# A change to a kernel

A Trainium2 kernel in raw Bass. Each change is traced through the code before it is run; then its result is given, and at the end why.

## The inputs

From the reference program:

~~~python
kernel_name = 'mk_flamingo_gated_d2_seqx_r4_f5c8e8'
~~~

The reference program's inputs, by name, type and shape:

~~~text
x: float32 [4, 512, 256]
ctx_1024: float32 [4, 512, 256]
mask_BxS2_bk1: bool [4, 512]
mask_SxS2_fk1: float32 [512, 512]
g_xattn: float32 [2]
g_ffn: float32 [2]
L0_xattn_relative_bias: float32 [1, 16, 512, 512]
L0_xattn_Wq: float32 [256, 256]
L0_xattn_bq: float32 [256]
L0_xattn_Wk: float32 [256, 256]
L0_xattn_bk: float32 [256]
L0_xattn_Wv: float32 [256, 256]
L0_xattn_bv: float32 [256]
L0_xattn_Wo: float32 [256, 256]
L0_xattn_bo: float32 [256]
L0_ffn_Wp1: float32 [256, 128]
L0_ffn_bp1: float32 [128]
L0_ffn_Wp2: float32 [128, 8]
L0_ffn_bp2: float32 [8]
L0_ffn_W1: float32 [8, 256, 512]
L0_ffn_b1: float32 [8, 512]
L0_ffn_W2: float32 [8, 512, 256]
L0_ffn_b2: float32 [8, 256]
L0_ffn_Wo: float32 [256, 256]
L0_ffn_bo: float32 [256]
L1_xattn_Wq: float32 [256, 256]
L1_xattn_bq: float32 [256]
L1_xattn_Wk: float32 [256, 256]
L1_xattn_bk: float32 [256]
L1_xattn_Wv: float32 [256, 256]
L1_xattn_bv: float32 [256]
L1_xattn_Wo: float32 [256, 256]
L1_xattn_bo: float32 [256]
L1_ffn_gate_w: float32 [8, 256]
L1_ffn_experts_gate_up: float32 [8, 704, 256]
L1_ffn_experts_down: float32 [8, 256, 352]
L1_ffn_shared_gate_w: float32 [704, 256]
L1_ffn_shared_up_w: float32 [704, 256]
L1_ffn_shared_down_w: float32 [256, 704]
L1_ffn_shared_expert_gate_w: float32 [1, 256]
~~~

## The kernel

This version passes the check below. Parts that the changes do not touch are left out, as marked.

~~~python
from contextlib import ExitStack
import concourse.bass as bass
from concourse import mybir
ALU = mybir.AluOpType
ACT = mybir.ActivationFunctionType
F32 = mybir.dt.float32
BF16 = mybir.dt.bfloat16
U32 = mybir.dt.uint32
U8 = mybir.dt.uint8
I32 = mybir.dt.int32
P = 128
HP = P // 2
B, S, D = 4, 512, 256
H, DH = 16, 16
N = B * S
DC = D // P
TT = N // P
QT = S // P
E0, F0, NAV = 8, 512, 128
E1, I1, SI = 8, 352, 704
GW = P // B
HG = 4
VW = 32
SCALE = 1.0 / DH ** 0.5
DW = D + 4
# ... lines 26 to 33 stand in the diff
SLOT_TILES = -(-(2 * TT + E1 - 1) // 4) * 4
USED_TILES = 2 * TT + E1 - 1
LAST_STEP = USED_TILES - (SLOT_TILES - 4)
TAIL = SI - 5 * P
UP_COLS = 5 * P + 2 * TAIL
SHARED_COLS = [[(0, 0, 0, I1), (I1, 1, 0, 3 * P - I1), (UP_COLS, 0, I1, I1), (UP_COLS + I1, 1, I1, 3 * P - I1)],
               [(3 * P, 1, 3 * P - I1, SI - 3 * P), (UP_COLS + 3 * P, 1, 3 * P, 2 * P),
                (SI, 1, 2 * I1 - TAIL, TAIL)]]
SHARED_ROWS = [[(0, 0, 0, 0, P), (1, 0, 0, P, P), (2, 0, 0, 2 * P, I1 - 2 * P), (2, I1 - 2 * P, 1, 0, 3 * P - I1)],
               [(0, 0, 1, 3 * P - I1, P), (1, 0, 1, 4 * P - I1, P), (2, P - TAIL, 1, I1 - TAIL, TAIL)]]
SHARED_LOADS = [16 * (len(SHARED_COLS[h]) + len(SHARED_ROWS[h])) for h in range(2)]
def chunks(n):
    return [(a, min(P, n - a)) for a in range(0, n, P)]
def load_context(eng, w, a, layer, ld):
    L = f"L{layer}_xattn_"
    eng.dma_start(w.qk[:, 1, :, :], a[L + "Wk"].rearrange("(c p) n -> p c n", p=P)).then_inc(ld.k, 16)
    eng.dma_start(w.bqk[:, 1, :], a[L + "bk"]).then_inc(ld.k, 16)
    for b in range(B):
        eng.dma_start(w.cT[:, :, b * S:(b + 1) * S],
                      a["ctxT"].rearrange("(c p) n -> p c n", p=P)[:, :, b * S:(b + 1) * S]).then_inc(ld.ctx[b], 16)
def load_rest(eng, sb, w, at, a, layer, ld):
    L = f"L{layer}_xattn_"
    if layer == 0:
        eng.dma_start(w.m8[:, :], a["keymask"]).then_inc(ld.mask, 16)
        eng.dma_start(sb.rawg[:, 0:2], a["g_xattn"].partition_broadcast(P)).then_inc(ld.gates, 16)
        eng.dma_start(sb.rawg[:, 2:4], a["g_ffn"].partition_broadcast(P)).then_inc(ld.gates, 16)
    eng.dma_start(w.bqk[:, 0, :], a[L + "bq"]).then_inc(ld.q, 16)
    eng.dma_start(w.bv[:, :], a[L + "bv"].partition_broadcast(P)).then_inc(ld.v, 16)
    if layer == 0:
        for b in range(B):
            eng.dma_start(sb.x[:, QT * b:QT * (b + 1), :], a["x"][b].rearrange("(t p) d -> p t d", p=P)
                          ).then_inc(ld.x[b], 16)
    eng.dma_start(w.v[:, :, :], a[L + "Wv"].rearrange("(c p) n -> p c n", p=P)).then_inc(ld.v, 16)
    eng.dma_start(w.qk[:, 0, :, :], a[L + "Wq"].rearrange("(c p) n -> p c n", p=P)).then_inc(ld.q, 16)
    eng.dma_start(w.bo[:, :], a[L + "bo"].partition_broadcast(P)).then_inc(ld.o, 16)
    eng.dma_start(w.o[:, :, :], a[L + "Wo"].rearrange("(c p) n -> p c n", p=P)).then_inc(ld.o, 16)
    if layer == 0:
        for j in range(2):
            load_bias(eng, at, a["bias"], 0, j)
    else:
        eng.dma_start(at.bias[:, 0, :, :], a["mask"].rearrange("(t p) k -> p t k", p=P)).then_inc(ld.mask, 16)
def load_bias(eng, at, bias_dram, hg, j):
    src = bias_dram.rearrange("(g j) (t p) k -> g j p t k", j=HG, p=P)
    eng.dma_start(at.bias[:, j, :, :], src[bass.ds(hg, 1), j, :, :, :].rearrange("g p t k -> (g p) t k")
# ... lines 78 to 84 stand in the diff
            eng.dma_start(dst[rows, b % 2, :, :], src[bass.ds(hg, 1)].rearrange("g p j t -> (g p) j t")
                          ).then_inc(at.qk_loaded[b % 2], 16)
    if per_head_bias:
        eng.dma_start(at.ks[KS:KS + 1, b % 2, :, :],
                      dram.keymask[b:b + 1, :].unsqueeze(1).to_broadcast([1, HG, S])
                      ).then_inc(at.qk_loaded[b % 2], 16)
def projection_phase(nc, sem, sb, w, at, a, dram, layer, ld, tag):
    mask_kept, mask_stored = sem(tag + "mask_kept"), sem(tag + "mask_stored")
    consts, gates_ready, q_scaled = sem(tag + "consts"), sem(tag + "gates_ready"), sem(tag + "q_scaled")
    stats_done, mv_done, var_ready = sem(tag + "stats_done"), sem(tag + "mv_done"), sem(tag + "var_ready")
    std_ready, rstd_ready = sem(tag + "std_ready"), sem(tag + "rstd_ready")
    norm_done, turned, xT_kept = sem(tag + "norm_done"), sem(tag + "turned"), sem(tag + "xT_kept")
    proj_done, head_done = sem(tag + "proj_done"), sem(tag + "head_done")
    rest_done, mid_done, low_done = sem(tag + "rest_done"), sem(tag + "mid_done"), sem(tag + "low_done")
    stored = [sem(tag + f"stored{i}") for i in range(PARTS)]
    NK = DC * B
    at.stored, at.loaded_ahead = stored, 1
    at.next_stored = [(stored[DC], 48), (stored[(NK + 1) % PARTS], 48 * ((NK + 1) // PARTS + 1))]
    v_done, v_copied = sem(tag + "v_done"), sem(tag + "v_copied")
    NT = 2 * NK
    NV = TT // 2
    def place(n):
        if n < NK:
            return 1, n % DC, n // DC
        return 0, n % NK // B, n % B
    def part_rows(n, part):
        which, mo, b = place(n)
        return dram.qk[which, mo * H // 2:(mo + 1) * H // 2, part if which else 2 - part, :, b * S:(b + 1) * S]
    with nc.Block() as block:
        @block.sync
        def _(sp):
            if layer == 0:
                load_rest(sp, sb, w, at, a, layer, ld)
                sp.wait_ge(mask_kept, 1)
                sp.dma_start(dram.keymask, w.mf[:, :]).then_inc(mask_stored, 16)
            for n in range(NT):
                if n == NK + B:
                    sp.wait_ge(stored[0], 48 * (NK // PARTS + 1))
                    if layer == 0:
                        sp.wait_ge(mask_stored, 16)
                        sp.wait_ge(consts, 3)
                    load_qk(sp, at, dram, layer == 0, 0, 0)
                sp.wait_ge(mid_done, n + 1)
                sp.dma_start(part_rows(n, 1), sb.parts[:, n % PARTS, 1, :]).then_inc(stored[n % PARTS], 16)
                sp.wait_ge(low_done, n + 1)
                sp.dma_start(part_rows(n, 2), sb.parts[:, n % PARTS, 2, :]).then_inc(stored[n % PARTS], 16)
            sp.wait_ge(ld.o, 32)
        @block.gpsimd
        def _(pool):
            if layer == 0:
                nc.gpsimd.memset(sb.ident[:, :], 0.0).then_inc(consts, 1)
                pool.wait_ge(consts, 1)
                nc.gpsimd.affine_select(out=sb.ident[:, :], in_=sb.ident[:, :], compare_op=ALU.not_equal, fill=1.0,
                                        base=0, pattern=[[-1, P]], channel_multiplier=1).then_inc(consts, 1)
                pool.wait_ge(consts, 2)
                nc.gpsimd.memset(at.qs[KS:KS + 1, :, :, :], 1.0).then_inc(consts, 1)
                pool.wait_ge(consts, 3)
            else:
                pool.nop().then_inc(consts, 3)
            nc.gpsimd.memset(at.vq[:, :, :, :, :], 0.0).then_inc(consts, 1)
            pool.wait_ge(consts, 4)
            nc.gpsimd.memset(at.vq[:, :, :, :, DH:DH + 1], 1.0).then_inc(consts, 1)
            pool.wait_ge(consts, 5)
            for n in range(NT):
                pool.wait_ge(mid_done, n + 1)
                if n >= PARTS:
                    pool.wait_ge(stored[n % PARTS], 48 * (n // PARTS))
                nc.gpsimd.tensor_tensor(sb.parts[:, n % PARTS, 2, :], sb.rest[:, n % 4, :], sb.parts[:, n % PARTS, 1, :],
                                        ALU.subtract).then_inc(low_done, 1)
        @block.tensor
        def _(pe):
            def project_v(v):
                if v == 0:
                    pe.wait_ge(ld.v, 32)
                if v >= NV // 2:
                    pe.wait_ge(xT_kept, 3 + (v - NV // 2) // 2)
                for i in range(2):
                    t = 2 * v + i
                    for c in range(DC):
                        last = nc.tensor.matmul(sb.ps[:, 4 + v % 4, i * D:(i + 1) * D],
# ... lines 165 to 180 left out
            def project(n):
                which, mo, b = place(n)
# ... lines 183 to 211 left out
        def _(act):
# ... lines 213 to 218 left out
            def head(n):
                which, mo, b = place(n)
# ... lines 221 to 240 left out
            head(NK)
            head(NK + 1)
            keep_x(2)
            keep_x(3)
            for n in range(NK + 2, NT):
                head(n)
                if layer == 0 and n == NT - 1:
                    for j in range(2, HG):
                        load_bias(act, at, a["bias"], 0, j)
            nc.scalar.activation(sb.warm[:, 1:2], sb.ident[:, 0:1], ACT.Exp)
        @block.vector
        def _(dve):
            def cut_parts(n):
                which, mo, b = place(n)
                dve.wait_ge(head_done, n + 1)
                if n >= 4:
                    dve.wait_ge(low_done, n - 3)
                nc.vector.scalar_tensor_tensor(sb.rest[:, n % 4, :], sb.ps[:, n % 4, :], w.bqk[:, which, mo:mo + 1],
                                               sb.parts[:, n % PARTS, 0, :], ALU.add, ALU.subtract).then_inc(rest_done, 1)
                dve.wait_ge(rest_done, n + 1)
                if n >= PARTS:
                    dve.wait_ge(stored[n % PARTS], 48 * (n // PARTS))
                nc.vector.tensor_copy(sb.parts[:, n % PARTS, 1, :], sb.rest[:, n % 4, :]).then_inc(mid_done, 1)
            def keep_v(v):
                dve.wait_ge(v_done, v + 1)
                nc.vector.tensor_tensor(
                    sb.v[:, 2 * v:2 * v + 2, :], sb.ps[:, 4 + v % 4, :].rearrange("p (a d) -> p a d", a=2),
                    w.bv[:, :].unsqueeze(1).to_broadcast([P, 2, D]), ALU.add).then_inc(v_copied, 1)
            def statistics(b):
                if layer == 0:
                    dve.wait_ge(ld.x[b], 16)
                for t in range(QT * b, QT * b + QT):
                    nc.vector.bn_stats(sb.stats[:, t, :], sb.x[:, t, :]).then_inc(stats_done, 1)
            def normalise(b):
                for t in range(QT * b, QT * b + QT):
                    nc.vector.tensor_scalar(sb.tok[:, t, 0:D], sb.x[:, t, :], sb.mv[:, t, 0:1], sb.rstd[:, t:t + 1],
                                            ALU.subtract, ALU.mult).then_inc(norm_done, 1)
            late = 0 if layer == 0 else 2
            for b in range(B):
                if b >= late:
                    cut_parts(b - late)
                statistics(b)
            for n in range(B - late, 4):
                cut_parts(n)
            for t in range(TT):
                dve.wait_ge(stats_done, t + 1)
                nc.vector.bn_aggr(sb.mv[:, t, :], sb.stats[:, t, :]).then_inc(mv_done, 1)
            dve.wait_ge(mv_done, TT)
            nc.vector.tensor_scalar(sb.rstd[:, :], sb.mv[:, :, 1], EPS, None, ALU.add).then_inc(var_ready, 1)
            if layer == 0:
                dve.wait_ge(ld.mask, 16)
                nc.vector.tensor_scalar(w.mf[:, :], w.m8[:, :].bitcast(U8), 1.0, -NEG, ALU.subtract, ALU.mult).then_inc(mask_kept, 1)
                dve.wait_ge(gates_ready, 1)
                nc.vector.tensor_scalar(sb.gate03[:, :], sb.gates[:, 2:3], 0.3, None, ALU.mult)
            dve.wait_ge(ld.q, 32)
            nc.vector.tensor_scalar(w.bqk[:, 0, :], w.bqk[:, 0, :], SCALE, None, ALU.mult).then_inc(q_scaled, 1)
            nc.vector.tensor_scalar(w.qk[:, 0, :, :], w.qk[:, 0, :, :], SCALE, None, ALU.mult).then_inc(q_scaled, 1)
            dve.wait_ge(std_ready, 1)
            nc.vector.reciprocal(sb.rstd[:, :], sb.std[:, :]).then_inc(rstd_ready, 1)
            dve.wait_ge(rstd_ready, 1)
            normalise(0)
            cut_parts(4)
            keep_v(0)
            keep_v(1)
            normalise(1)
            cut_parts(5)
            keep_v(2)
            keep_v(3)
            normalise(2)
            cut_parts(6)
            normalise(3)
            cut_parts(7)
            for n in range(NK, NT):
                cut_parts(n)
            if layer == 1:
                dve.wait_ge(ld.mask, 16)
                nc.vector.tensor_scalar(at.bias[:, 0, :, :], at.bias[:, 0, :, :], MASK_C, None, ALU.mult)
            dve.wait_ge(ld.o, 32)
            nc.vector.tensor_scalar(w.bo[:, :], w.bo[:, :], sb.gates[:, layer:layer + 1], None, ALU.mult)
            for v in range(NV // 2, NV):
# ... lines 321 to 327 stand in the diff
    biased = sem(tag + "biased")
    less_max = sem(tag + "less_max")
    pool_less_max = sem(tag + "pool_less_max")
    turned = sem(tag + "turned")
    exp0, exp1 = sem(tag + "exp0"), sem(tag + "exp1")
    v_ready = sem(tag + "v_ready")
    av_done = sem(tag + "av_done")
    out_kept = sem(tag + "out_kept")
    out_turned = sem(tag + "out_turned")
    sums_ready = sem(tag + "sums_ready")
    out_done = sem(tag + "out_done")
    granted = sem(tag + "granted")
    GROUPS = H // HG
    M = HG * B
    def groups(eng, body):
        for hg in range(GROUPS):
            body(hg, hg == 0, hg == GROUPS - 1)
    def before(hg, b):
        return (hg, b - 1) if b else (hg - 1, B - 1)
    ring = []
    for u in range(GROUPS * M * QT):
        ring.append((biased, u + 1 + 2))
        g, at_tile = divmod(u - 9, 16)
        if at_tile == 0 and g >= 2:
            ring.append((out_done, g - 2 + 1 + 1))
    ring += [(out_done, GROUPS * B - 1 + 1), (out_done, GROUPS * B + 1)]
# ... lines 354 to 360 stand in the diff
        return (0, 1, 7)[place % 3]
    def slot(b, j):
        return j + HG * (b % 2) if j < HG - 1 else j
    with nc.Block() as block:
        @block.sync
        def _(sp):
            def zero_slots(hg):
                sp.wait_ge(at.zeros_ready, 2)
                rows = slice(hg * SLOT_TILES // GROUPS, (hg + 1) * SLOT_TILES // GROUPS)
                dst = dram.xs.rearrange("(r p) d -> p r d", p=P)[:, rows, :]
                sp.dma_start(dst[:, :, 0:D], sb.zeros[:, :].unsqueeze(1).to_broadcast([P, SLOT_TILES // GROUPS, D])
                             ).then_inc(zeroed, 16)
                sp.dma_start(dst[:, :, D:DW], sb.spare[:, rows, :].bitcast(F32)).then_inc(zeroed, 16)
            def body(hg, first, last):
                for parts_stored, count in at.next_stored if first else ():
                    sp.wait_ge(parts_stored, count)
                for b in range(at.loaded_ahead if first else 1, B):
                    sp.wait_ge(scores_done, (hg * 4 + b) * 16 + 16)
                    load_qk(sp, at, dram, per_head_bias, hg, b)
                    for i in range(PARTS) if first and b == 1 else ():
                        sp.wait_ge(at.stored[i], STORED)
                    if zeroed is not None and b == 2:
                        zero_slots(hg)
                if not last:
                    sp.wait_ge(scores_done, (hg * 4 + 4) * 16 + 16)
                    load_qk(sp, at, dram, per_head_bias, hg + 1, 0)
                    for j in range(HG if per_head_bias else 0):
                        sp.wait_ge(biased, hg * 64 + 4 * (M - HG + j) + 4 + 2)
                        load_bias(sp, at, bias_dram, hg + 1, j)
            groups(sp, body)
# ... lines 391 to 406 stand in the diff
                for kt in range(QT):
                    if kt % 2 == 0:
                        pe.wait_ge(exp1 if kt else exp0, hg * M + m + 1)
                    for qt in range(QT):
                        for r in range(2):
                            rows, col = slice(r * HP, (r + 1) * HP), (kt % 2 * QT + qt) * HP
                            last = nc.tensor.transpose(sb.ps[:, 2 + kt // 2 * 2 + r, col:col + HP],
                                                       at.s[m % 4][rows, qt, kt * P:(kt + 1) * P],
                                                       sb.ident[rows, rows])
                    if kt % 2 == 1:
                        last.then_inc(turned, 1)
            def values(hg, b, kt):
                pe.wait_ge(exp1 if kt >= 2 else exp0, hg * M + HG * b + HG + 1)
                if kt == 0:
                    pe.wait_ge(v_ready, hg * B + b + 1)
                    pe.wait_ge(out_kept, hg * B + b + 1)
                for j in range(HG):
                    pair = at.pT[:, slot(b, j), kt // 2 * 2:kt // 2 * 2 + 2, :].rearrange(
                        "p r (k t s) -> p k t r s", k=2, t=QT)
                    last = nc.tensor.matmul(sb.ps[VW * j:VW * (j + 1), 6, :], at.vq[:, b % 2, kt, j, :],
                                            pair[:, kt % 2, :, :, :], start=(kt == 0), stop=(kt == QT - 1))
                if kt == QT - 1:
                    last.then_inc(av_done, 1)
            def turn_out(hg, b):
                pe.wait_ge(out_kept, hg * B + b + 2)
                place = out_place[hg * B + b]
                pe.wait_ge(*ring[place - 3])
                for qt in range(QT):
# ... lines 435 to 442 stand in the diff
                    ahead = not (last and m + 2 >= M)
# ... lines 444 to 455 stand in the diff
                        values(hg, B - 1, kt)
                    turn_out(hg, B - 1)
            groups(pe, body)
        @block.vector
        def _(dve):
            dve.nop().then_inc(biased, 2)
            dve.nop().then_inc(out_done, 1)
            def add_bias(hg, m, qts):
                b, j = m % M // HG, m % HG
                for qt in qts:
                    u = 4 * m + qt + 1
                    if per_head_bias and b == 0 and qt == 0:
                        dve.wait_ge(bias_loaded[j], (hg + (m // M + 1)) * 16)
                    dve.wait_ge(scores_done, hg * 64 + (u + 32))
                    if qt == 0:
                        dve.wait_ge(turned, (hg * M + m) * 2 + 2)
                    dve.sem_inc(granted, 1)
                    nc.vector.tensor_tensor_reduce(
                        at.s[m % 4][:, qt, :], sb.ps[:, ring_bank(tile_place[u - 1 + hg * 64]), :], at.bias[:, j if per_head_bias else 0, qt, :],
                        -1.0, 3.0e38, ALU.add, ALU.min, at.nmax[:, m % 4, qt:qt + 1]).then_inc(biased, 1)
            def turned_out(hg, b):
                return sb.ps[:, ring_bank(out_place[hg * B + b]), :].rearrange("p (t j w) -> p t j w", t=QT, j=HG)
            def invert_sums(hg, b):
                dve.wait_ge(out_turned, hg * B + b + 2)
                dve.wait_ge(out_done, hg * B + b + 1)
                nc.vector.reciprocal(at.rsum[:, :, :], turned_out(hg, b)[:, :, :, DH]).then_inc(sums_ready, 1)
            def normalise(hg, b):
                dve.wait_ge(sums_ready, hg * B + b + 1)
                dst = sb.tok[:, b * QT:(b + 1) * QT, 0:D].rearrange("p t (g f) -> p g t f", g=GROUPS)
                nc.vector.tensor_tensor(
                    dst[:, bass.ds(hg, 1), :, :].rearrange("p g t (j d) -> p (g t) j d", j=HG),
                    turned_out(hg, b)[:, :, :, 0:DH], at.rsum[:, :, :].unsqueeze(3).to_broadcast([P, QT, HG, DH]),
                    ALU.mult).then_inc(out_done, 1)
            add_bias(0, 0, range(QT))
            add_bias(0, 1, range(QT))
            def body(hg, first, last):
                for m in range(M):
                    b, j = m // HG, m % HG
                    ahead = not (last and m + 2 >= M)
                    if ahead:
                        add_bias(hg, m + 2, (0, 1))
                    if j == 0 and not (first and b < 2):
                        invert_sums(*before(*before(hg, b)))
                        normalise(*before(*before(hg, b)))
                    if ahead:
                        add_bias(hg, m + 2, (2, 3))
                if last:
                    invert_sums(hg, B - 2)
                    normalise(hg, B - 2)
                    invert_sums(hg, B - 1)
                    normalise(hg, B - 1)
            groups(dve, body)
        @block.scalar
        def _(act):
            act.nop().then_inc(exp0, 1)
            act.nop().then_inc(exp1, 1)
            act.nop().then_inc(out_kept, 1)
            def subtract_max(hg, m, qts):
                for qt in qts:
                    act.wait_ge(biased, hg * 64 + 4 * m + qt + 1 + 2)
                    s = at.s[m % 4][:, qt, :]
                    nc.scalar.activation(s, s, ACT.Identity, bias=at.nmax[:, m % 4, qt:qt + 1],
                                         scale=-1.0).then_inc(less_max, 1)
            def exps(hg, m, half, done):
                act.wait_ge(turned, (hg * M + m) * 2 + half + 1 + 8)
                nc.scalar.activation(at.pT[:, slot(m // HG, m % HG), 2 * half:2 * half + 2, :],
                                     sb.ps[:, 2 + 2 * half:4 + 2 * half, :], ACT.Exp).then_inc(done, 1)
            def keep_out(hg, b):
                act.wait_ge(av_done, hg * B + b + 1 + 2)
                act.wait_ge(out_turned, hg * B + b + 1)
                nc.scalar.activation(at.oT[:, :], sb.ps[:, 6, :], ACT.Copy).then_inc(out_kept, 1)
            subtract_max(0, 0, range(act_tiles(0)))
            for i in range(PARTS):
                act.wait_ge(at.stored[i], STORED)
            def body(hg, first, last):
                for m in range(M):
                    b, j = m // HG, m % HG
                    if j == 3 and not (first and b == 0):
                        keep_out(*before(hg, b))
                    if first and m == 0:
                        subtract_max(0, 1, range(act_tiles(1)))
# ... lines 537 to 543 stand in the diff
        @block.gpsimd
        def _(pool):
            pool.nop().then_inc(turned, 8)
            pool.nop().then_inc(av_done, 2)
            pool.nop().then_inc(out_turned, 1)
            def subtract_max(hg, m, qts):
                for qt in qts:
                    pool.wait_ge(biased, hg * 64 + 4 * m + qt + 1 + 2)
                    s = at.s[m % 4][:, qt, :]
                    nc.gpsimd.tensor_tensor(s, at.nmax[:, m % 4, qt:qt + 1].to_broadcast([P, S]), s,
                                            ALU.subtract).then_inc(pool_less_max, 1)
            def keep_values(hg, b):
                pool.wait_ge(av_done, hg * B + b + 1)
                src = sb.v[:, b * QT:(b + 1) * QT, :].rearrange("p t (g f) -> p g t f", g=GROUPS)
                nc.gpsimd.tensor_copy(
                    at.vq[:, b % 2, :, :, 0:DH],
                    src[:, bass.ds(hg, 1), :, :].rearrange("p g t (j d) -> p (g t) j d", j=HG)).then_inc(v_ready, 1)
            for m in range(2):
                subtract_max(0, m, range(act_tiles(m), QT))
            def body(hg, first, last):
                for m in range(M):
# ... lines 565 to 571 stand in the diff
    bias_added, proj_done, added = sem(tag + "bias_added"), sem(tag + "proj_done"), sem(tag + "added")
    stats_done, mv_done, var_ready = sem(tag + "stats_done"), sem(tag + "mv_done"), sem(tag + "var_ready")
    std_ready, rstd_ready = sem(tag + "std_ready"), sem(tag + "rstd_ready")
    norm_done, turned, xT_kept = sem(tag + "norm_done"), sem(tag + "turned"), sem(tag + "xT_kept")
    router_loaded = sem(tag + "router_loaded")
    gw_padded, gated, gate_kept = sem(tag + "gw_padded"), sem(tag + "gated"), sem(tag + "gate_kept")
    def tile_of(buf, g):
        return buf.rearrange("p (b q) d -> p b q d", q=QT)[:, :, QT - 1 - g, :]
    def turned_tile_of(g):
        return sb.xT[:, :, :].rearrange("p c (b q s) -> p c b q s", b=B, q=QT)[:, :, :, QT - 1 - g, :]
    with nc.Block() as block:
        @block.sync
        def _(sp):
            sp.wait_ge(gw_padded, 1)
            load_gate(sp, m, args, router_loaded)
        @block.tensor
        def _(pe):
            def turn(g, bank):
                for c in range(DC):
                    for b in range(B):
                        last = nc.tensor.transpose(sb.ps[:, bank + c, b * P:(b + 1) * P],
                                                   tile_of(sb.tok, g)[:, b, c * P:(c + 1) * P], sb.ident[:, :])
                return last
            def turn_attention(g):
                if g >= 2:
                    pe.wait_ge(tok_kept, g - 1)
                turn(g, 2 * (g % 2)).then_inc(tok_turned, 1)
            def turn_normed(g):
                pe.wait_ge(norm_done, B * (g + 1))
                if g >= 2:
                    pe.wait_ge(xT_kept, g - 1)
                else:
                    pe.wait_ge(tok_kept, g + 3)
                turn(g, 2 * (g % 2)).then_inc(turned, 1)
            def project(g):
                pe.wait_ge(tok_kept, g + 1)
                for v in range(2):
                    if g >= 2:
                        pe.wait_ge(added, 2 * (g - 2) + v + 1)
                    for i in range(2):
                        for c in range(DC):
                            last = nc.tensor.matmul(sb.ps[:, 4 + 2 * (g % 2) + v, i * D:(i + 1) * D],
                                                    turned_tile_of(g)[:, c, 2 * v + i, :], w.o[:, c, :],
                                                    start=(c == 0), stop=(c == DC - 1))
                    last.then_inc(proj_done, 1)
            def gate_logits(g):
                pe.wait_ge(xT_kept, g + 1)
                if g == 0:
                    pe.wait_ge(router_loaded, 16)
                    pe.wait_ge(added, 6)
                q = QT - 1 - g
                for c in range(DC):
                    for b in range(B):
                        last = nc.tensor.matmul(sb.ps[GW * b:GW * (b + 1), 4, q * P:(q + 1) * P], m.gw[:, c, :],
                                                turned_tile_of(g)[:, c, b, :], start=(c == 0), stop=(c == DC - 1))
                if g == QT - 1:
                    last.then_inc(gated, 1)
            def turn_logits():
                pe.wait_ge(gate_kept, 1)
                for q in range(QT):
                    last = nc.tensor.transpose(sb.ps[:, 5, q * P:(q + 1) * P], m.lgT[:, q * P:(q + 1) * P],
                                               sb.ident[:, :])
                last.then_inc(m.logits_done, 1)
            turn_attention(0)
            turn_attention(1)
            project(0)
            turn_attention(2)
            project(1)
            turn_attention(3)
            project(2)
            turn_normed(0)
            project(3)
            turn_normed(1)
            gate_logits(0)
            turn_normed(2)
            gate_logits(1)
            turn_normed(3)
            gate_logits(2)
            gate_logits(3)
            turn_logits()
# ... lines 652 to 721 left out
def middle_phase(nc, sem, sb, w, at, a, dram, f, ld, stored, cleared, tag):
# ... lines 723 to 742 left out
        after = [key[2 * b], key[2 * b + 1]] + (query[b - 1] if b else []) + (query[b] if b == B - 1 else [])
# ... lines 744 to 764 left out
    with nc.Block() as block:
# ... lines 766 to 817 left out
        def _(pool):
# ... lines 819 to 824 left out
            nc.gpsimd.memset(at.vq[:, :, :, :, DH:DH + 1], 1.0).then_inc(consts, 1)
# ... lines 826 to 848 left out
        def _(pe):
# ... lines 850 to 922 left out
            def values(v):
                take_d(("v", v))
                pe.wait_ge(ld.v, 32)
                pe.wait_ge(ld.ctx[v // 2], 16)
                for i in range(2):
                    t = 2 * v + i
                    for c in range(DC):
                        last = nc.tensor.matmul(sb.ps[:, d_bank(("v", v)), i * D:(i + 1) * D],
                                                w.cT[:, c, t * P:(t + 1) * P], w.v[:, c, :],
                                                start=(c == 0), stop=(c == DC - 1))
                last.then_inc(d_done, 1)
# ... lines 934 to 954 left out
            values(0)
            turn(B + 1)
            values(1)
            route_up(1)
            values(2)
            route(1)
            values(3)
# ... lines 962 to 986 left out
            values(B)
            values(B + 1)
            for use in query[B - 1]:
                project(use)
            values(B + 2)
            values(B + 3)
        @block.scalar
        def _(act):
# ... lines 995 to 998 left out
            def root(k):
                rows = slice(QT * (k % B), QT * (k % B + 1))
                act.wait_ge(var_ready, k + 1)
                nc.scalar.activation(sb.std[:, rows], sb.rstd[:, rows], ACT.Sqrt).then_inc(std_ready, 1)
# ... lines 1003 to 1179 left out
def mixture_phase(nc, sem, sb, m, args, scr, zeroed, out):
    E, IC, ST = E1, chunks(I1), SLOT_TILES
# ... lines 1182 to 1211 left out
    def shared_rows(half, i):
        return slice(P - TAIL, P) if joint(half, i) else slice(0, P)
# ... lines 1214 to 1226 left out
    with nc.Block() as block:
        @block.sync
        def _(sp):
# ... lines 1230 to 1240 left out
            def body(it, first, last):
# ... lines 1242 to 1260 left out
        def _(pool):
# ... lines 1262 to 1270 left out
            nc.gpsimd.tensor_copy(m.count[:, :], m.count_i[:, :]).then_inc(padded, 1)
# ... lines 1272 to 1282 left out
            pool.wait_ge(zeroed, 16 * 2 * (H // HG))
# ... lines 1284 to 1308 left out
            def body(it, first, last):
                for u in range(step_tiles(last)):
# ... lines 1311 to 1313 left out
                    elif not first:
# ... lines 1315 to 1320 left out
        def _(pe):
# ... lines 1322 to 1404 left out
            def body(it, first, last):
                earlier = None if first else expert_of(it - 1, 3)
                for u in range(step_tiles(last)):
                    expert = expert_of(it, u)
                    if not (first and u == 0):
# ... lines 1410 to 1413 left out
                    if not (first and u == 0):
# ... lines 1415 to 1429 left out
        def _(act):
# ... lines 1431 to 1435 left out
            def shared_silu(blocks):
                for half, b in blocks:
                    for i in range(SC):
# ... lines 1439 to 1442 left out
                        src = slice(0, TAIL) if joint(half, i) else slice(0, P)
# ... lines 1444 to 1460 left out
            def body(it, first, last):
                for u in range(step_tiles(last)):
                    if not (first and u == 0):
# ... lines 1464 to 1472 left out
        def _(dve):
# ... lines 1474 to 1482 left out
            def gating():
# ... lines 1484 to 1504 left out
                iota = m.count[:, 0:E].unsqueeze(1).to_broadcast([P, TT, E])
# ... lines 1506 to 1515 left out
            def slots():
                dve.wait_ge(ranks_done, 1)
                tile = [P, TT, E]
                before = sb.ps[:, 6, 0:TT * E].rearrange("p (t e) -> p t e", e=E)
# ... lines 1520 to 1524 left out
                link(nc.vector.tensor_scalar(m.edge[:, :], m.count[:, 0:TT], float(P), None, ALU.mult))
# ... lines 1526 to 1532 left out
                link(nc.vector.tensor_tensor(m.upto[:, :, :], m.upto[:, :, :], before, ALU.add))
# ... lines 1534 to 1539 left out
                link(nc.vector.tensor_tensor(m.past[:, :, :], m.count[:, :].unsqueeze(2).to_broadcast([P, ST, E]),
# ... lines 1541 to 1544 left out
            def shared_prod(half, b):
                for i in range(SC):
                    k, g, rows = shared_tile(half, b, i), half * B + b, shared_rows(half, i)
# ... lines 1548 to 1551 left out
                    nc.vector.tensor_tensor(hidden(half, b, i)[rows], m.g[rows, k % 2, :],
                                            sb.ps[rows, bank, :], ALU.mult).then_inc(s_prod, 1)
# ... lines 1554 to 1587 left out
            def body(it, first, last):
                for u in range(step_tiles(last)):
# ... lines 1590 to 1592 left out
                    elif not first:
# ... lines 1594 to 1611 left out
def build(nc, a, out):
    ctx = ExitStack()
    with ctx:
# ... lines 1615 to 1619 left out
        def buffers(stack):
            def made(name, shape, dt):
                names[0] += 1
                return stack.enter_context(nc.sbuf_tensor(f"{name}_{names[0]}", shape, dt))
# ... lines 1624 to 1626 left out
        sb, buf = Names(), buffers(ctx)
        sb.x = buf("x", [P, TT, D], F32)
        sb.tok = buf("tok", [P, TT, DW], F32)
        sb.xT = buf("xT", [P, DC, N], F32)
        sb.ident = buf("ident", [P, P], F32)
        sb.stats = buf("stats", [P, TT, 6], F32)
        sb.mv = buf("mv", [P, TT, 2], F32)
        sb.std = buf("std", [P, TT], F32)
        sb.rstd = buf("rstd", [P, TT], F32)
        sb.gates = buf("gates", [P, 4], F32)
        sb.rawg = buf("rawg", [P, 4], F32)
        sb.gate03 = buf("gate03", [P, 1], F32)
        sb.warm = buf("warm", [P, 2], F32)
        sb.zeros = buf("zeros", [P, D], F32)
        sb.spare = buf("spare", [P, SLOT_TILES, DW - D], I32)
        sb.ps = ctx.enter_context(nc.psum_tensor("ps", [P, 8, 512], F32))
# ... lines 1643 to 1649 left out
        scratch.qk = [dram(f"qk_scratch{i}", [2, H, 3, DH, N], BF16) for i in range(2)]
# ... lines 1651 to 1655 left out
        def attention_buffers(layer, at, made):
            sb.v = made("v", [P, TT, D], F32)
            at.bias = made("bias", [P, HG if layer == 0 else 1, QT, S], F32)
            at.qs = made("qs", [P, 2, HG, S], BF16)
            at.ks = made("ks", [P, 2, HG, S], BF16)
            at.vq = made("vq", [P, 2, QT, HG, VW], F32)
# ... lines 1662 to 1671 left out
        mem, pm, at = ExitStack(), ExitStack(), Names()
# ... lines 1673 to 1675 left out
        for layer in range(2):
            if layer == 0:
                at.qk_loaded = [sem(f"qk_loaded{i}") for i in range(2)]
            at.bias_loaded = [sem(f"bias_loaded{j}") for j in range(HG)]
# ... lines 1680 to 1684 left out
            with ExitStack() as am:
# ... lines 1686 to 1689 left out
                at.pT = buf("pT", [P, 2 * HG - 1, QT, S], F32)
                at.oT = buf("oT", [P, S], F32)
                at.nmax = buf("nmax", [P, 4, QT], F32)
                at.rsum = buf("rsum", [P, QT, HG], F32)
# ... lines 1694 to 1702 left out
            with ExitStack() as fm:
                if layer == 0:
# ... lines 1705 to 1726 left out
                    at.qk_loaded = [ctx.enter_context(nc.semaphore(f"L1_qk_loaded{i}")) for i in range(2)]
# ... lines 1728 to 1733 left out
                else:
# ... lines 1735 to 1750 left out
                    m.count = buf("count", [P, SLOT_TILES], F32)
# ... lines 1752 to 1755 left out
                    m.tiles = buf("tiles", [P, E1], F32)
# ... lines 1757 to 1785 left out
    for half in range(2):
        load_shared(sp, m, a, half)
    sp.wait_ge(router_loaded, 16)
def load_shared(sp, m, a, half):
    for place, h, src, n in SHARED_COLS[half]:
        sp.dma_start(m.sgu[:, :, place:place + n],
                     a["gate_up"][E1 + h].rearrange("(c p) f -> p c f", p=P)[:, :, src:src + n]
                     ).then_inc(m.half_loaded[half], 16)
    for chunk, row, h, src, n in SHARED_ROWS[half]:
        sp.dma_start(m.sdn[row:row + n, half, chunk, :], a["down"][E1 + h, src:src + n, :]
# ... lines 1796 to 1838 left out
~~~

## The check

Each version is built for the chip and then run in the instruction-level simulator with its race detector on. The run must end, and the outputs must be finite and agree with the reference within bounds. A version can fail by a data race, a semaphore race, a deadlock, NaN or inf, wrong values, a read of memory that it has not written, or a refusal by the build. The simulator fills memory that was never written with NaN and refuses most reads of bytes that still belong to an earlier tile.

## Change 1, to the kernel above

~~~diff
--- before.py
+++ after.py
@@ -26,8 +26,8 @@
 EPS = 1e-5
 NEG = -1.0e30
 MASK_C = -1000000000.0
-RUNS = [(0, 3), (3, 2), (5, 1)]
-KS = DH * 6
+RUNS = [(0, 3), (HP, 2), (HP + 2 * DH, 1)]
+KS = HP + 2 * DH
 PARTS = 8
 STORED = 48 * (4 * B // PARTS)
 EARLY = 2
@@ -78,7 +78,8 @@
                   ).then_inc(at.bias_loaded[j], 16)
 def load_qk(eng, at, dram, per_head_bias, hg, b):
     for start, count in RUNS:
-        rows = slice(start * DH, (start + count) * DH)
+        row = start + (1 if per_head_bias and start == KS else 0)
+        rows = slice(row, row + count * DH)
         for which, dst, first in ((0, at.qs, 3 - count), (1, at.ks, 0)):
             src = dram.qk[which, :, first:first + count, :, b * S:(b + 1) * S].rearrange(
                 "(g j) s d t -> g (s d) j t", j=HG)
@@ -321,7 +322,7 @@
                 keep_v(v)
 def attention_phase(nc, sem, sb, at, dram, bias_dram, zeroed, tag):
     per_head_bias = bias_dram is not None
-    K = KS + 1 if per_head_bias else KS
+    halves = [slice(0, 3 * DH), slice(HP, HP + 3 * DH + (1 if per_head_bias else 0))]
     LOADS = 2 * len(RUNS) + (1 if per_head_bias else 0)
     qk_loaded, bias_loaded = at.qk_loaded, at.bias_loaded
     scores_done = sem(tag + "scores_done")
@@ -354,7 +355,7 @@
     tile_place = [i for i, (read, _) in enumerate(ring) if read is biased]
     out_place = [i for i, (read, _) in enumerate(ring) if read is out_done]
     def act_tiles(n):
-        return 2 if n < 2 else 1
+        return 2 if n < 2 or n % HG == HG - 1 else 1
     def less_by_act(n):
         return sum(act_tiles(i) for i in range(n + 1))
     def ring_bank(place):
@@ -391,16 +392,21 @@
         @block.tensor
         def _(pe):
             pe.nop().then_inc(scores_done, 32)
-            def scores(hg, m, qts):
-                b, j = m % M // HG, m % HG
-                for qt in qts:
-                    if j == 0 and qt == 0:
-                        pe.wait_ge(qk_loaded[b % 2], (hg * 2 + (m // HG) // 2 + 1) * (16 * LOADS))
-                    place = tile_place[hg * 64 + 4 * m + qt]
+            def half_score(hg, m, qt, half, first):
+                b, j, rows = m % M // HG, m % HG, halves[half]
+                return nc.tensor.matmul(sb.ps[:, ring_bank(tile_place[hg * 64 + 4 * m + qt]), :],
+                                        at.qs[rows, b % 2, j, qt * P:(qt + 1) * P], at.ks[rows, b % 2, j, :],
+                                        start=first, stop=not first)
+            def scores(hg, m, q0):
+                for i in range(2):
+                    if m % HG == 0 and q0 + i == 0:
+                        pe.wait_ge(qk_loaded[m // HG % 2], (hg * 2 + (m // HG) // 2 + 1) * (16 * LOADS))
+                    place = tile_place[hg * 64 + 4 * m + q0 + i]
                     if place >= 3:
                         pe.wait_ge(*ring[place - 3])
-                    nc.tensor.matmul(sb.ps[:, ring_bank(place), :], at.qs[0:K, b % 2, j, qt * P:(qt + 1) * P],
-                                     at.ks[0:K, b % 2, j, :], start=True, stop=True).then_inc(scores_done, 1)
+                    half_score(hg, m, q0 + i, i, True)
+                for i in range(2):
+                    half_score(hg, m, q0 + i, 1 - i, False).then_inc(scores_done, 1)
             def turn(hg, m):
                 pe.wait_ge(less_max, less_by_act(hg * M + m))
                 pe.wait_ge(pool_less_max, QT * (hg * M + m + 1) - less_by_act(hg * M + m))
@@ -435,8 +441,9 @@
                     last = nc.tensor.transpose(sb.ps[:, ring_bank(place), qt * P:(qt + 1) * P], at.oT[:, qt * P:(qt + 1) * P],
                                                sb.ident[:, :])
                 last.then_inc(out_turned, 1)
-            scores(0, 0, range(QT))
-            scores(0, 1, range(QT))
+            for m in range(2):
+                scores(0, m, 0)
+                scores(0, m, 2)
             def body(hg, first, last):
                 for m in range(M):
                     b, j = m // HG, m % HG
@@ -444,12 +451,12 @@
                     if not (first and b == 0):
                         values(*before(hg, b), j)
                     if ahead:
-                        scores(hg, m + 2, (0, 1))
+                        scores(hg, m + 2, 0)
                     if j == 0 and not (first and b < 2):
                         turn_out(*before(*before(hg, b)))
                     turn(hg, m)
                     if ahead:
-                        scores(hg, m + 2, (2, 3))
+                        scores(hg, m + 2, 2)
                 if last:
                     turn_out(hg, B - 2)
                     for kt in range(QT):
@@ -537,7 +544,7 @@
                     exps(hg, m, 0, exp0)
                     exps(hg, m, 1, exp1)
                     if not (last and m + 2 >= M):
-                        subtract_max(hg, m + 2, (0,))
+                        subtract_max(hg, m + 2, range(act_tiles(hg * M + m + 2)))
                 if last:
                     keep_out(hg, B - 1)
             groups(act, body)
@@ -565,7 +572,7 @@
                     if m % HG == 1:
                         keep_values(hg, m // HG)
                     if not (last and m + 2 >= M):
-                        subtract_max(hg, m + 2, (1, 2, 3))
+                        subtract_max(hg, m + 2, range(act_tiles(hg * M + m + 2), QT))
             groups(pool, body)
 def output_phase(nc, sem, sb, w, tag, args, m):
     tok_turned, tok_kept = sem(tag + "tok_turned"), sem(tag + "tok_kept")
~~~

### Trace

1. The diff, hunk by hunk.
 - `RUNS` and `KS`: row starts become 0, 64 and 96. `KS` is 64 + 32 = 96, against 16 * 6 = 96 before.
 - `load_qk`: destination partitions of `at.qs` and `at.ks`.
 - `K` is replaced by `halves`, the contraction rows.
 - `act_tiles`: the split of max subtraction between ACT and Pool, with `less_max` and `pool_less_max`.
 - `scores`: two matmuls per tile into ring banks 0, 1, 7; moves the increments of `scores_done`.
 - Prologue and body calls of `scores` take a start `q0`.
 - ACT and Pool calls of `subtract_max` take ranges from `act_tiles`.

2. Row layout, layer 0. Run (0, 3) fills rows 0..47. Run (64, 2) fills 64..95. Run (96, 1) has `start == KS`, so `row` = 97 and it fills 97..112. The mask goes to `at.ks[96:97]`, and `memset(at.qs[KS:KS+1], 1.0)` still covers row 96. `halves` are 0..47 and 64..112 (49 rows), every one written. In layer 1 the last run fills 96..111 and the second half is 64..111. Is any row of 48..63 or 113..127 read? No matmul names one, so no NaN fill enters. `HP` and `DH` are defined above `RUNS`.

3. Do q and k rows still pair up? For count 3, q takes stored parts 0..2 (low, mid, high) and k takes high, mid, low. For count 2, q starts at 1 (mid, high) and k has high, mid. For count 1, q is high and k is high. Both destinations use the same `rows`, so the six products stand. The mask row multiplies 1.0. In layer 0 the 49-row half is 32 + 1 + 16. The term set is unchanged.

4. Load counts. Six DMAs, plus one in layer 0, each give 16; `LOADS` is 7 or 6, as the loop issues. The mask row at 96 and the run at 97 do not overlap, so those DMAs need no mutual order. The ones row is written before the first matmul: SP waits `consts` 3 before `load_qk`, and PE waits for that load. The layer 1 preload stands in left-out lines; its `load_qk` call covers rows within the same buffers, and nothing printed puts another tenant in rows 97..111 of them.

5. Legality of the operands. Both matmul inputs start at partition 0 or 64 with at most 49 rows, inside a 64-row tile. The output is 128 partitions by 512 fp32, one bank. The Trainium skill, "TensorE: Matmul & The Clock Gate", asks for start partitions 0/32/64/96, with the row tile taken from where the operands start. Rows 64..112 stay in the tile at 64. These are acceptable.

6. Do two row tiles write one bank at the same time? The PSUM page says different row tiles may not write one bank × quadrant together and that software must keep them apart. For tiles 0 and 1 the order is: bank 0 half 0, bank 1 half 1, bank 0 half 1, bank 1 half 0.
 - The first and second may overlap, in banks 0 and 1.
 - The third uses the same array rows as the second, so it streams behind the second. The same TensorE page states that matmuls start and end in program order, so the first has ended when the second ends.
 - The fourth may overlap the third, in banks 1 and 0; the second on bank 1 precedes the third on the same rows.
 The crossing `i`, then `1 - i`, keeps equal halves adjacent at the middle, and banks differ wherever the halves differ. The next pair starts with half 0, behind the fourth's half 0, in bank 7 (place 2), then half 1 in bank 0 after its ring wait.

7. Accumulation flags. `start=first` clears the bits of the tile's own bank; the other tile's opening matmul is in another bank. Places p and p + 1 modulo 3 always differ. The second matmul has `start=False` over exactly the same columns and partitions, so it adds. Masked tiles absorb -1e30 in either order, and an unmasked key adds 0.

8. Ring waits now both precede the first increment. Can a pair wait on its own reader? The output place is appended after u = 9, 25, 41 and so on once g >= 2, that is after an odd tile, so pairs (8, 9) and (10, 11) are never split. Within a pair the second place is first + 1, and its wait is on first − 2, an earlier reader.
 - First: tile 3, place 3, waits `ring[0]`, which is biased 3: tile 0 read. DVE reaches it on `scores_done` 33, given by the first pair.
 - Middle, g = 2: tiles 40, 41, output, 42, 43. Tile 42 waits for tile 40's reader, tile 43 for tile 41's, both in DVE's `(0, 1)` call. Tile 44 waits on `out_done` for that output, tile 45 on tile 42. DVE runs invert and normalise, then `(2, 3)`, in iteration m, and PE asks in m + 1.
 - Last: m = 13 issues the final tiles; the tail `turn_out` calls still wait `ring[place - 3]`.
 No wait points forward.

9. What does each `scores_done` increment cover? The third matmul completes tile q0 and gives the first; the fourth completes q0 + 1 and gives the second. DVE waits in that order. At a multiple of 16 all reads of the 16 tiles are complete, so SP's reload wait still protects `at.qs` and `at.ks`. The `qk_loaded` wait fires for m % 4 == 0 and q0 + i == 0, before the first matmul. For m = 16, `m // HG % 2` is 0 and the count is hg * 2 + 3, equal to the old expression.

10. The subtraction split. `act_tiles` gives 2, 2, 1, 2, 1, 1, 1, 2 for n = 0..7. ACT takes `range(act_tiles(n))` and Pool the rest, with n = hg * 16 + m + 2 in both. Turn of n = 3 waits `less_max` 2+2+1+2 = 7 and `pool_less_max` 16 − 7 = 9; Pool does 2+2+3+2 = 9. At n = 63: ACT has 64 + 2 + 16 = 82, Pool 256 − 82 = 174. Each tile has one subtractor, and the sums match.

11. Does ACT's extra tile block? In iteration m it waits for biased tile qt 1 of m + 2. PE scored that pair before `turn(m)`, and DVE reads it in the `(0, 1)` call before any output work, so no dependence on later ACT work arises. Overwrites of `at.s[m % 4]` and `nmax` follow `turned`, which follows both subtraction semaphores.

12. Forecast. No printed line yields a fault. The riskiest new access is the accumulation of both row tiles into one bank without a semaphore, closed by the order `half_score(..., i, True)` then `half_score(..., 1 - i, False)`. Residual risk lies in how the simulator treats row tiles sharing a bank and in the unseen layer 1 preload. The version should meet the check.

Verdict before the run: it passes the check (chance of passing: 86 in 100).

### Result

The version failed with a data race.

~~~text
PsumBankConflict: PSUM bank conflict (core 0): PE WRITE(ps) and the earlier PE WRITE(ps) both use PSUM bank 0, partitions 0-31, and nothing orders them: the earlier instruction is PE instruction #97 and engine PE is only synchronized with PE instructions through #96. PSUM collision: two Tensor Engine matmuls from different row tiles (stationary operands at SBUF partitions 0 and 64, tiling mode 64x128) write the same PSUM bank quadrant (partitions 0-127 and 0-127) without ordering. The PE array runs different row tiles of one tiling mode concurrently; on trn2 this is NRT error 1004 (PSUM_COLLISION) at 4 or more fp32 columns per matmul and silently wrong sums at 1-2 columns.
Prior Instruction I-811 :  PE Matmult wait:S[qk_loaded0]>=112 out=[dt.float32@ps_set:[[4096, 128], [1, 512]]] in=[dt.bfloat16@ks_20_set:[[4096, 48], [1, 512]], dt.bfloat16@qs_19_set:[[4096, 48], [1, 128]]] start_tensor_calc=True stop_tensor_calc=False tile_size=(64, 128) tile_position=(0, 0) 
Current Instruction I-813 :  PE Matmult out=[dt.float32@ps_set:[[4096, 128], [1, 512]]] in=[dt.bfloat16@ks_20_set+262144:[[4096, 49], [1, 512]], dt.bfloat16@qs_19_set+262144:[[4096, 49], [1, 128]]] start_tensor_calc=False stop_tensor_calc=True tile_size=(64, 128) tile_position=(64, 0)  update:S[a0_scores_done]++1
~~~

## Trying a fix

The message sets I-811, a write of bank 0 from the row tile at partition 0 (48 rows, start True), against I-813, a write of the same bank from the row tile at 64 (49 rows, stop True). PE is synchronized only through #96, and I-811 is #97. These are tile 0's two `half_score` calls. The change replaced one matmul over `0:K` by an opening loop and a closing loop. In each pair both closing calls, `1 - i`, write the bank opened from the other row tile, and no wait stands between the loops. Step 6 relied on completion order through the middle matmul, but queue order does not keep apart the writes of different row tiles of one tiling mode into one PSUM bank and quadrant. Each closing matmul needs a completion wait on its opening one. One wait between the loops supplies both and keeps each loop's two row tiles free to overlap.

~~~diff
--- before.py
+++ after.py
@@ -324,4 +324,5 @@
     per_head_bias = bias_dram is not None
     halves = [slice(0, 3 * DH), slice(HP, HP + 3 * DH + (1 if per_head_bias else 0))]
+    opened = sem(tag + "opened")
     LOADS = 2 * len(RUNS) + (1 if per_head_bias else 0)
     qk_loaded, bias_loaded = at.qk_loaded, at.bias_loaded
@@ -405,5 +406,6 @@
                     if place >= 3:
                         pe.wait_ge(*ring[place - 3])
-                    half_score(hg, m, q0 + i, i, True)
+                    half_score(hg, m, q0 + i, i, True).then_inc(opened, 1)
+                pe.wait_ge(opened, hg * 64 + 4 * m + q0 + 2)
                 for i in range(2):
                     half_score(hg, m, q0 + i, 1 - i, False).then_inc(scores_done, 1)
~~~

`opened` gains 2 per call of `scores`, and calls run in tile order, so `hg * 64 + 4 * m + q0 + 2` counts exactly the openings issued so far, up to 256. No increment is left uncounted, and the wait needs no later instruction. A bank's next user still waits on `ring`, whose reader follows the closing matmul. The new risks are one more semaphore per attention phase and a second fault in the layer 1 preload, likely in left-out lines; both look small. Chance of passing: 85 in 100.

The patched version passed the check.

The run confirms that completion waits between openings and closings satisfy the check; the patched version was not run on a chip. The patch cures the fault and keeps the change. It gives up overlap between the opening and closing loops: the one wait also holds the first closing matmul for the other bank's opening, which its own bank does not need. No further place in the printed lines needs the same mend.

## Why change 1 failed

The Trainium skill's PSUM page decides this: different row tiles may not access one bank at the same time, and software must synchronise them. Before the change, one matmul over `at.qs[0:K, ...]` with `start=True, stop=True` filled each score tile, so no second row tile added to its bank. Whether this exact pair collides on a chip is unclear: the page's measured error 1004 settles no case with a same-row matmul between.

The trace in hindsight. Step 6 went wrong. It cited the right rule, then closed it with "it streams behind the second" and "the first has ended when the second ends". That shows at most that the first ends no later than the second. It does not show that the first has ended when the third starts. The TensorE page says that the next matmul's fill overlaps the previous one's drain, so the second need not have ended either. The step's "banks differ wherever the halves differ" is also false: the first and third matmuls are different halves in bank 0, and the second and fourth are different halves in bank 1.

The printed code showed two `half_score` calls on one `tile_place`, from `halves` at 0 and `HP`, with no `wait_ge` on the first. Step 12 named this very access as the riskiest, and closed it with issue order alone. Its "No printed line yields a fault" is false for that reason.

The sums of step 10 (7 and 9, 82 and 174) recount correctly, and the patched version leaves the `act_tiles` split as the change made it.

To carry over. When matmuls from different row tiles of one tiling mode write one PSUM bank and quadrant, whether they accumulate or not, look for a semaphore wait, direct or through another engine, or an explicit drain, that orders the later write after the earlier one has completed. A contraction split over row tiles is one such case. Queue order, or a matmul on another bank between them, does not satisfy the checker.
